# A change to a kernel

A Trainium2 kernel in raw Bass. Each change is traced through the code before it is run; then its result is given, and at the end why.

## The kernel

This version passes the check below. Parts that the changes do not touch are left out, as marked.

~~~python
import numpy as np
def build_program(nc, t, out):
    from contextlib import ExitStack
    import concourse.bass as bass
    from concourse import mybir
    f32, bf16, f16 = mybir.dt.float32, mybir.dt.bfloat16, mybir.dt.float16
    i32 = mybir.dt.int32
    ALU, ACT, AX = mybir.AluOpType, mybir.ActivationFunctionType, mybir.AxisListType
    ds = bass.ds
    P = 128
    SEQS, T = t["x"].shape
    VOCAB, DM = t["L0_tok_emb"].shape
    LAYERS, DI, NS = t["L0_tok_A_log"].shape
    K = t["L0_attn_conv_w"].shape[1]
    R = t["L0_tok_dt_proj_w"].shape[1]
    RM = t["L0_attn_W_dt"].shape[1]
    HID = t["L0_ffn_w_out"].shape[1]
    NC = DI // P
    TT = T // P
    HK = DM // 2
    ITS = LAYERS * SEQS
    MIX_TILES = 2 * NC + 1
    GROUPS = 2 * NC
    TILES = MIX_TILES + GROUPS * NS
    ROUND = 12582912.0
    TINY = 1e-30
    ctx = ExitStack()
    with ctx:
        ctx.enter_context(nc.allow_non_contiguous_dma(reason="small parameters, one element per partition"))
        used = [0]
        def sb(name, shape, dt):
            n = int(np.prod(shape[1:])) * (4 if dt in (f32, i32) else 2)
            used[0] += (n + 31) // 32 * 32
            return ctx.enter_context(nc.sbuf_tensor(name, list(shape), dt))
        def sem(name):
            return ctx.enter_context(nc.semaphore(name))
        ps = ctx.enter_context(nc.psum_tensor("ps", [P, 8, 512], f32))
        C_BANK, XR_BANK, Z_BANK, DTP_BANK = (4, 7), (5, 6, 5), (6, 6, 6), (5, 6, 5)
        def bank(i, p0=0, p1=P, n=512):
            return ps[p0:p1, i, 0:n]
# ... lines 41 to 47 left out
        W_COLS = TILES * P
        arena = sb("arena", [P, 3 * W_COLS // 2], f32)
        at = [0]
        def part(shape, dt=f32):
            n = int(np.prod(shape[1:]))
            words = n if dt == f32 else (n + 1) // 2
            a = arena[0:shape[0], at[0]:at[0] + words]
            at[0] += (words + 7) // 8 * 8
            if dt != f32:
                a = a.bitcast(dt)
            if len(shape) == 3:
                a = a.rearrange("p (a b) -> p a b", a=shape[1])
            if len(shape) == 4:
                a = a.rearrange("p (a b c) -> p a b c", a=shape[1], b=shape[2])
            return a
# ... lines 63 to 65 left out
        out_w = part([P, NC, DM])
# ... lines 67 to 78 left out
        WA = part([P, TILES, P], f16)
        WB = part([P, TILES, P], f16)
        WC = part([P, TILES, P], f16)
# ... lines 82 to 101 left out
        zs2 = sb("zs2", [P, 2, NC, T], f32)
        decay = sb("decay", [P, 2, NC, T], f32)
        dbu = sb("dbu", [P, 2, NC, T], f32)
        hs = sb("hs", [P, NC, T], f32)
        b_sb = sb("b_sb", [P, 2, T], f32)
        xr_pad = sb("xr_pad", [P, NC, K - 1 + T], f32)
        xc = sb("xc", [P, NC, T], f32)
# ... lines 109 to 114 left out
        D_tok = sb("D_tok", [P, LAYERS, NC], f32)
# ... lines 116 to 136 left out
        woutT = sb("woutT", [P, NC, DM], f32)
# ... lines 138 to 150 left out
        def w_first(q):
            return 0 if isinstance(q, int) and q == 0 else q * NS - (NS - MIX_TILES)
        assert used[0] <= 208 * 1024 - 1024, used[0]
        S = {}
        def s(name):
            if name not in S:
                S[name] = sem(name)
            return S[name]
        par_loaded, ids_loaded, gathered = s("par_loaded"), s("ids_loaded"), s("gathered")
        N_PAR = 6 * LAYERS + 6 + 8
# ... lines 161 to 163 left out
        def _(sp):
            def load(dst, src, name="par_loaded"):
                if name == "par_loaded":
                    loads[0] += 1
                sp.dma_start(dst, src).then_inc(s(name), 16)
            sp.wait_ge(s("xp_cleared"), 1)
            sp.dma_start(ids[:, :], t["x"].rearrange("b (j p) -> p (b j)", p=P)).then_inc(ids_loaded, 16)
            def tower_weights(it):
# ... lines 172 to 182 left out
                if not isinstance(it, int) or it > 0:
                    sp.wait_ge(s("out_done"), it)
                load(out_w[:, :, :], t["L0_tok_out_proj_w"][ds(lay, 1), :, :].rearrange("l (c p) n -> p (l c) n", p=P), "out_w_loaded")
            for l in range(LAYERS):
# ... lines 187 to 217 left out
            load(stage[:, NC + 4, 0:NC * RM].rearrange("p (c r) -> p c r", c=NC), t["L0_attn_W_dt"].rearrange("(c p) r -> p c r", p=P), "w_staged")
            sp.wait_ge(s("m_h_added"), SEQS)
            load(f_w1[:, :, :], t["L0_ffn_w_in"].rearrange("(a p) k -> p a k", p=P), "f_loaded")
            load(f_w2[:, :, :], t["L0_ffn_w_out"].rearrange("(a p) n -> p a n", p=HK), "f_loaded")
            load(f_g1[:, :], t["L0_ffn_g_in"].rearrange("(o k) -> o k", o=1).to_broadcast([P, DM]), "f_loaded")
            load(f_g2[:, :], t["L0_ffn_g_out"].rearrange("(o k) -> o k", o=1).to_broadcast([P, HID]), "f_loaded")
            with sp.Fori(0, SEQS) as b:
                sp.wait_ge(s("f_h_added"), b + 1)
                sp.dma_start(out[ds(b, 1)].rearrange("b (j p) k -> p (b j) k", p=P), h[:, ds(b * TT, TT), :]).then_inc(s("stored"), 16)
            sp.wait_ge(s("stored"), 16 * SEQS)
        @block.gpsimd
        def _(pool):
            g = nc.gpsimd
            def held():
                column[0] += 1
                g.tensor_tensor(scratch[:, column[0]:column[0] + 1], consts[:, 0:1], consts[:, 0:1], ALU.mult)
# ... lines 234 to 242 left out
            g.memset(ones[:, :], 1.0).then_inc(s("consts_made"), 1)
            pool.wait_ge(s("ids_clamped"), 1)
            for j in range(SEQS * TT):
                g.indirect_dma_start(out=h[:, j, :], out_offset=None, in_=t["L0_tok_emb"][:, :],
                                     in_offset=bass.IndirectOffsetOnAxis(ap=ids[:, j:j + 1], axis=0)).then_inc(gathered, 16)
            def softplus_sum(nx):
                pool.wait_ge(s("sp_logs"), nx + 1)
                g.tensor_tensor(sp_r, sp_l, sp_r, ALU.add).then_inc(s("sp_summed"), 1)
            def xdt_product(nx, par):
                pool.drain()
                pool.wait_ge(s("delta_ready"), nx + 1)
                held()
                g.tensor_tensor(xdt2[:, 0].rearrange("p c t -> p (c t)"), d_flat(par), u_flat(par), ALU.mult).then_inc(s("xdt_ready"), 1)
                pool.drain()
            def d_flat(par):
                return delta2[:, ds(par, 1), :, :].rearrange("p a c t -> p (a c t)")
            def u_flat(par):
                return u2[:, ds(par, 1), :].rearrange("p a t -> p (a t)")
            def unit(it, n):
                pool.wait_ge(s("b_copied"), NS * it + n + 1)
                if n >= 2:
                    pool.wait_ge(s("scan_done"), NS * it + n - 1)
                g.tensor_tensor(dbu[:, n % 2], xdt2[:, 0], b_sb[:, n % 2:n % 2 + 1, :].to_broadcast([P, NC, T]), ALU.mult)\
                    .then_inc(s("dbu_done"), 1)
            softplus_sum(0)
            xdt_product(0, 0)
            with pool.Fori(0, ITS - 1) as it:
                for n in range(NS - 1):
                    unit(it, n)
                softplus_sum(it + 1)
                unit(it, NS - 1)
                xdt_product(it + 1, (it + 1) & 1)
            for n in range(NS):
                unit(ITS - 1, n)
            pool.wait_ge(s("h_added"), ITS + 1)
            def scale_group(q, n):
                pool.wait_ge(s("w_rowmax"), q + 1)
                if not isinstance(q, int):
                    pool.wait_ge(s("w_low"), 8 * q - 4)
                inv = rinv[:, 0:n].rearrange("p (n o) -> p n o", o=1)
                g.tensor_tensor(scaled_a[:, 0:n, :], stage[:, 0:n, 0:P], inv.to_broadcast([P, n, P]), ALU.mult)
                for k0 in (0, DM - P):
                    last = g.tensor_tensor(scaled_b[:, 0:n, k0:k0 + DM - P], stage[:, 0:n, P:DM], inv.to_broadcast([P, n, DM - P]), ALU.mult)
                last.then_inc(s("w_scaled"), 1)
            scale_group(0, 8)
            with pool.Fori(1, GROUPS + 1) as q:
                scale_group(q, NS)
            with pool.Fori(0, SEQS) as b:
                pool.wait_ge(s("m_delta_ready"), b + 1)
                g.tensor_tensor(xdt_m, delta_m, xc[:, :, :], ALU.mult).then_inc(s("m_xdt_ready"), 1)
                pool.drain()
                for n in range(NS):
                    for c in range(NC):
                        pool.wait_ge(s("m_b_copied"), NC * (NS * b + n) + c + 1)
                        if n >= 2 and c == 0:
                            pool.wait_ge(s("m_scan_done"), NS * b + n - 1)
                        g.tensor_tensor(dbu[:, n % 2, c, :], xdt_m[:, c, :], b_m[:, c, :], ALU.mult).then_inc(s("m_dbu_done"), 1)
        @block.scalar
        def _(act):
            A = nc.scalar.activation
            def held():
                column[0] += 1
                A(scratch[:, column[0]:column[0] + 1], consts[:, 0:1], ACT.Copy)
            act.wait_ge(s("A_clamped"), 1)
            A(A_tok[:, :, :, :], A_tok[:, :, :, :], ACT.Exp)
            A(A_mix[:, :, :], A_mix[:, :, :], ACT.Exp).then_inc(s("A_exp"), 1)
            act.wait_ge(gathered, 16 * SEQS * TT)
            xn = tokbuf
            def p0(nx, b):
                for j in range(TT):
                    A(xn[:, j, 0:DM], h[:, ds(b * TT + j, 1), :].rearrange("p a k -> p (a k)"), ACT.Square, accum_out=stat[:, j:j + 1])
                act.drain()
                A(stat[:, 4:8], stat[:, 0:4], ACT.Sqrt, bias=eps5, scale=1.0 / DM).then_inc(s("rms_rooted"), 1)
            def p1(nx, b):
                act.wait_ge(s("rms_inv"), nx + 1)
                held()
                for j in range(TT):
                    last = A(xn[:, j, 0:DM], h[:, ds(b * TT + j, 1), :].rearrange("p a k -> p (a k)"), ACT.Copy, scale=stat[:, 8 + j:9 + j])
                last.then_inc(s("xn_scaled"), 1)
            def p2(nx, lay):
                act.wait_ge(s("xn_turned"), nx + 1)
                held()
                for a in range(2):
                    last = A(xnT[:, a, :], bank(5 + a, 0, HK), ACT.Copy, scale=nw_tok[:, ds(lay, 1), a])
                last.then_inc(s("xnT_ready"), 1)
            def p3(nx, c):
                act.wait_ge(s("xr_done"), NC * nx + c + 1)
                A(xr_pad[:, c, K - 1:], bank(XR_BANK[c]), ACT.Copy).then_inc(s("xr_copied"), 1)
            def p4(nx, par, c):
                act.wait_ge(s("z_done"), NC * nx + c + 1)
                held()
                A(zs2[:, ds(par, 1), c, :].rearrange("p a t -> p (a t)"), bank(Z_BANK[c]), ACT.Copy).then_inc(s("z_copied"), 1)
            def silu_u(nx, par):
                act.wait_ge(s("conv_done"), nx + 1)
                held()
                A(u2[:, ds(par, 1), :].rearrange("p a t -> p (a t)"), xc[:, :, :].rearrange("p c t -> p (c t)"), ACT.Silu).then_inc(s("u_ready"), 1)
            def silu_z(par):
                z = zs2[:, ds(par, 1), :, :].rearrange("p a c t -> p (a c t)")
                A(z, z, ACT.Silu).then_inc(s("zs_ready"), 1)
            def p5(nx, par):
                act.wait_ge(s("bc_done"), nx + 1)
                held()
                A(pieces[:, ds(par, 1), :].rearrange("p a t -> p (a t)"), bank(5), ACT.Copy).then_inc(s("pieces_high"), 1)
                A(dtT, bank(5, 0, R), ACT.Copy).then_inc(s("dt_copied"), 1)
            def p6(nx, lay, chunks):
                for c in chunks:
                    act.wait_ge(s("dtp_done"), NC * nx + c + 1)
                    held()
                    bias = dtb_tok[:, ds(lay, 1), c]
                    A(sp_e[:, c, :], bank(DTP_BANK[c]), ACT.Abs, bias=bias)
                    A(sp_r[:, c, :], bank(DTP_BANK[c]), ACT.Relu, bias=bias).then_inc(s("dtp_copied"), 1)
                if chunks[-1] != NC - 1:
                    return
                act.drain()
                A(sp_e[:, :, :], sp_e[:, :, :], ACT.Exp, scale=-1.0)
                act.drain()
                A(sp_l, sp_e[:, :, :], ACT.Ln, bias=1.0).then_inc(s("sp_logs"), 1)
            def unit(it, par, lay, n):
                if n == 0:
                    act.wait_ge(s("delta_ready"), it + 1)
                if n >= 2:
                    act.wait_ge(s("scan_done"), NS * it + n - 1)
                act.wait_ge(s("b_spread"), NS * it + n + 1)
                A(b_sb[:, n % 2, :], bank(3), ACT.Copy).then_inc(s("b_copied"), 1)
                for c in range(NC):
                    last = A(decay[:, n % 2, c, 1:], delta2[:, ds(par, 1), c, 1:].rearrange("p a t -> p (a t)"), ACT.Exp,
                             scale=A_tok[:, ds(lay, 1), c, n])
                last.then_inc(s("decay_ready"), 1)
            def exp_and_ln():
                nc.scalar.preload_act_table_set("natural_log_exp_and_others")
            p0(0, 0); p1(0, 0); p2(0, 0)
            for c in range(NC):
                p3(0, c)
            silu_u(0, 0)
            for c in range(NC):
                p4(0, 0, c)
            exp_and_ln()
            p5(0, 0); p6(0, 0, (0, 1, 2))
            with act.Fori(0, ITS - 1) as it:
                nx = it + 1
                b, lay, par, nl, npar = (it + 1) & (SEQS - 1), it // SEQS, it & 1, (it + 1) // SEQS, (it + 1) & 1
                act.wait_ge(s("h_added"), it + 1)
                held()
                p0(nx, b)
                exp_and_ln()
                for n in range(NS):
                    unit(it, par, lay, n)
                    if n == 2:
                        p1(nx, b)
                    if n == 4:
                        p2(nx, nl)
                    if n == 6:
                        p3(nx, 0)
                        p3(nx, 1)
                    if n == 7:
                        p3(nx, 2)
                    if n == 9:
                        p4(nx, npar, 0)
                        silu_u(nx, npar)
                        silu_z(par)
                        exp_and_ln()
                    if n == 11:
                        p4(nx, npar, 1)
                        p5(nx, npar)
                    if n == 12:
                        p4(nx, npar, 2)
                    if n == 13:
                        p6(nx, nl, (0, 1))
                    if n == 14:
                        p6(nx, nl, (2,))
            for n in range(NS):
                unit(ITS - 1, (ITS - 1) & 1, LAYERS - 1, n)
            silu_z((ITS - 1) & 1)
            act.wait_ge(s("h_added"), ITS + 1)
            def high_parts(q, steps):
                def tiles(W, k):
                    return W[:, ds(w_first(q) + 4 * k, 4), :].rearrange("p a o -> p (a o)")
                before = 8 * q - 4 if not isinstance(q, int) else 0
                for k in range(steps):
                    act.wait_ge(s("w_turned"), before + 2 * k + 1)
                    A(tiles(WA, k), bank(2 * k), ACT.Copy).then_inc(s("w_high"), 1)
                    act.wait_ge(s("w_turned"), before + 2 * k + 2)
                    A(tiles(WC, k), bank(2 * k + 1), ACT.Copy).then_inc(s("w_high"), 1)
            high_parts(0, 2)
            with act.Fori(1, GROUPS + 1) as q:
                high_parts(q, 4)
            act.wait_ge(s("small_turned"), 1)
            A(wresT[:, :, :], ps[0:HK, 0:2, 0:DI], ACT.Copy)
            A(woutT[:, :, :], ps[:, 2:5, 0:DM], ACT.Copy)
            A(wdtT[:, :], ps[0:RM, 5, 0:DI], ACT.Copy).then_inc(s("small_copied"), 1)
            with act.Fori(0, SEQS) as b:
                act.wait_ge(s("m_stats1"), b + 1)
                A(stat[:, 40:44], stat[:, 33:41:2], ACT.Sqrt, bias=eps5).then_inc(s("m_root1"), 1)
                act.wait_ge(s("m_stats2"), b + 1)
                A(stat[:, 40:44], stat[:, 33:41:2], ACT.Sqrt, bias=eps5).then_inc(s("m_root2"), 1)
                act.wait_ge(s("m_turned"), b + 1)
                A(hlnT[0:HK, 0:2, :], ps[0:HK, 0:2, :], ACT.Copy)
                for a in range(2):
                    A(xnf[:, a, :], bank(2 + a), ACT.Identity, scale=lnp[:, a, 0:1], bias=lnp[:, a, 1:2])
# ... lines 442 to 461 left out
                def decays(n):
                    if n >= 2:
                        act.wait_ge(s("m_scan_done"), NS * b + n - 1)
                    for c in range(NC):
                        last = A(decay[:, n % 2, c, 1:], delta_m[:, c, 1:], ACT.Exp, scale=A_mix[:, c, n:n + 1])
                    last.then_inc(s("m_decay_ready"), 1)
# ... lines 468 to 476 left out
                act.wait_ge(s("m_gated"), b + 1)
                A(sq_m, hs[:, :, :], ACT.Square).then_inc(s("m_squared"), 1)
                act.wait_ge(s("m_mean_done"), b + 1)
                A(rt_m, bank(6), ACT.Sqrt, bias=eps6, scale=1.0 / DI).then_inc(s("m_root3"), 1)
            act.wait_ge(s("f_wT_psum"), 1)
            for a in range(2):
                A(f_w1T[:, a, :], ps[0:HK, 2 * a:2 * a + 2, :].rearrange("p a b -> p (a b)"), ACT.Copy)
            A(f_w2T, ps[:, 4:6, 0:2 * DM].rearrange("p a (b n) -> p a b n", b=2), ACT.Copy).then_inc(s("f_wT_ready"), 1)
            with act.Fori(0, SEQS) as b:
                act.wait_ge(s("f_stats"), b + 1)
# ... lines 487 to 492 left out
                act.wait_ge(s("f_turned"), b + 1)
                A(f_xT, ps[0:HK, 0:2, :], ACT.Copy).then_inc(s("f_xT_ready"), 1)
                for j in range(TT):
                    act.wait_ge(s("f_up_done"), TT * b + j + 1)
# ... lines 497 to 504 left out
        def _(dve):
# ... lines 506 to 515 left out
            dve.drain()
            v.tensor_tensor(idf[:, :], idf[:, :], neg[:, :], ALU.add)
            dve.drain()
            v.tensor_scalar(idf[:, :], idf[:, :], 0.0, float(VOCAB - 1), ALU.max, ALU.min)
            dve.drain()
            v.tensor_copy(ids[:, :], idf[:, :]).then_inc(s("ids_clamped"), 1)
            dve.wait_ge(par_loaded, 16 * N_PAR)
            v.tensor_scalar(A_tok[:, :, :, :], A_tok[:, :, :, :], 81.0, None, ALU.min)
            v.tensor_scalar(A_mix[:, :, :], A_mix[:, :, :], 81.0, None, ALU.min).then_inc(s("A_clamped"), 1)
            v.tensor_reduce(sm[:, 0:1], lnr[:, 0, :], AX.X, ALU.max, apply_absolute_value=True)
            v.tensor_reduce(sm[:, 1:2], lnr[:, 1, :], AX.X, ALU.max, apply_absolute_value=True)
            dve.drain()
            v.tensor_scalar(sm[:, 2:3], sm[:, 0:1], 14.0, None, ALU.mult)
            dve.drain()
            v.tensor_tensor(sm[:, 3:4], sm[:, 2:3], sm[:, 1:2], ALU.add)
            dve.drain()
            v.tensor_scalar(sm[:, 4:5], sm[:, 3:4], 1.0 / 16, TINY, ALU.mult, ALU.max)
            dve.drain()
            v.reciprocal(sm[:, 5:6], sm[:, 4:5])
            dve.drain()
            v.tensor_scalar(lnp[:, :, :], lnp[:, :, :], sm[:, 5:6], None, ALU.mult)
            dve.wait_ge(s("A_exp"), 1)
            v.tensor_scalar(A_tok[:, :, :, :], A_tok[:, :, :, :], -1.0, None, ALU.mult)
            v.tensor_scalar(A_mix[:, :, :], A_mix[:, :, :], -1.0, None, ALU.mult)
            dve.wait_ge(s("ident_made"), 1)
            v.tensor_copy(ident_b[:, :], ident[:, :]).then_inc(s("h_added"), 1)
            def flat(buf, par):
                return buf[:, ds(par, 1), :, :].rearrange("p a c t -> p (a c t)")
            def p1(nx):
                dve.wait_ge(s("rms_rooted"), nx + 1)
                v.reciprocal(stat[:, 8:12], stat[:, 4:8]).then_inc(s("rms_inv"), 1)
            def conv(cw, cb, name, value):
                for c in range(NC):
                    v.tensor_scalar(xc[:, c, :], xr_pad[:, c, K - 1:], cw(c, K - 1), cb(c), ALU.mult, ALU.add)
                for k in range(K - 2, -1, -1):
                    dve.drain()
                    for c in range(NC):
                        last = v.scalar_tensor_tensor(xc[:, c, :], xr_pad[:, c, k:k + T], cw(c, k), xc[:, c, :], ALU.mult, ALU.add)
                last.then_inc(s(name), 1)
            def p4(nx, lay):
                dve.wait_ge(s("xr_copied"), NC * (nx + 1))
                conv(lambda c, k: cw_tok[:, ds(lay, 1), c, k], lambda c: cb_tok[:, ds(lay, 1), c], "conv_done", nx)
            def p6(nx, par):
                pc = pieces[:, ds(par, 1), :].rearrange("p a t -> p (a t)")
                dve.wait_ge(s("pieces_high"), nx + 1)
                v.tensor_tensor(r1[64:P, :], bank(5, 64, P), pc[64:P, :], ALU.subtract)
                dve.drain()
                v.tensor_copy(pc[64:P, :], r1[64:P, :])
                dve.drain()
                v.tensor_tensor(pc[96:P, :], r1[96:P, :], pc[96:P, :], ALU.subtract).then_inc(s("pieces_ready"), 1)
            def p7(nx, par):
                dve.wait_ge(s("sp_logs"), nx + 1)
                v.tensor_scalar(xc[:, :, :], sp_e[:, :, :], 1.0, -1.0, ALU.add, ALU.add)
                dve.drain()
                v.tensor_tensor(xc[:, :, :], sp_e[:, :, :], xc[:, :, :], ALU.subtract)
                dve.drain()
                dve.wait_ge(s("sp_summed"), nx + 1)
                v.tensor_tensor(flat(delta2, par), sp_r.rearrange("p c t -> p (c t)"), xc[:, :, :].rearrange("p c t -> p (c t)"), ALU.add).then_inc(s("delta_ready"), 1)
            def unit(it, n):
                dve.drain()
                dve.wait_ge(s("decay_ready"), NS * it + n + 1)
                dve.wait_ge(s("dbu_done"), NS * it + n + 1)
                v.tensor_tensor_scan(hs[:, :, :].rearrange("p c t -> p (c t)"),
                                     decay[:, n % 2].rearrange("p c t -> p (c t)"),
                                     dbu[:, n % 2].rearrange("p c t -> p (c t)"), 0.0, ALU.mult, ALU.add).then_inc(s("scan_done"), 1)
                dve.drain()
                dve.wait_ge(s("c_spread"), NS * it + n + 1)
                if n >= 2:
                    dve.wait_ge(s("summed"), NS * it + n - 1)
                cb = C_BANK[n % 2]
                v.tensor_tensor(prod[:, n % 2], hs[:, :, :], ps[:, cb:cb + 1, :].to_broadcast([P, NC, T]), ALU.mult).then_inc(s("c_used"), 1)
            def gate(it, lay, par):
                dve.wait_ge(s("summed"), NS * (it + 1))
                dve.wait_ge(s("zs_ready"), it + 1)
                uu = u2[:, ds(par, 1), :].rearrange("p a (c t) -> p (a c) t", c=NC)
                for c in range(NC):
                    v.scalar_tensor_tensor(hs[:, c, :], uu[:, c, :], D_tok[:, ds(lay, 1), c], bank(c), ALU.mult, ALU.add)
                dve.drain()
                v.tensor_tensor(hs[:, :, :], hs[:, :, :], zs2[:, ds(par, 1), :, :].rearrange("p a c t -> p (a c) t"), ALU.mult).then_inc(s("gated"), 1)
            def add_out(name, hb, value_sem, value):
                dve.wait_ge(s(value_sem), value)
                hv = hb.rearrange("p (a j) k -> p a j k", a=2)
                v.tensor_tensor(hv, hv, ps[:, 0:2, 0:2 * DM].rearrange("p a (j k) -> p a j k", j=2), ALU.add).then_inc(s(name), 1)
            def hseq(b):
                return h[:, ds(b * TT, TT), :]
            dve.wait_ge(s("rms_rooted"), 1)
            p1(0); p4(0, 0); p6(0, 0); p7(0, 0)
            with dve.Fori(0, ITS - 1) as it:
                nx, b, lay, par, nl, npar = it + 1, it & (SEQS - 1), it // SEQS, it & 1, (it + 1) // SEQS, (it + 1) & 1
                for n in range(NS):
                    unit(it, n)
                    if n == 0:
                        p1(nx)
                    if n == 7:
                        p4(nx, nl)
                    if n == 10:
                        p6(nx, npar)
                    if n == NS - 2:
                        p7(nx, npar)
                gate(it, lay, par)
                add_out("h_added", hseq(b), "out_done", it + 1)
            for n in range(NS):
                unit(ITS - 1, n)
            gate(ITS - 1, LAYERS - 1, (ITS - 1) & 1)
            add_out("h_added", hseq(SEQS - 1), "out_done", ITS)
            dve.drain()
            v.memset(rmax[:, :], 1.0)
            v.memset(stage[:, MIX_TILES - 1:MIX_TILES + 1, :], 0.0).then_inc(s("stage_cleared"), 1)
            dve.drain()
            def low_parts(q, steps):
                n, first = 4 * steps, w_first(q)
                before = 8 * q - 4 if not isinstance(q, int) else 0
                dve.wait_ge(s("w_staged"), 32 + 16 * q)
                v.tensor_reduce(rraw[:, 0:n], stage[:, 0:n, :], AX.X, ALU.max, apply_absolute_value=True)
                dve.drain()
                v.tensor_scalar(rraw[:, 0:n], rraw[:, 0:n], TINY, None, ALU.max)
                dve.drain()
                v.tensor_scalar(rmax[:, ds(first, n)], rraw[:, 0:n], sm[:, 4:5], None, ALU.mult)
                v.reciprocal(rinv[:, 0:n], rraw[:, 0:n]).then_inc(s("w_rowmax"), 1)
                def tiles(W, k, p0=0):
                    return W[p0:P, ds(first + 4 * k, 4), :].rearrange("p a o -> p (a o)")
# ... lines 637 to 646 left out
            dve.drain()
            def layer_stats(src):
                for j in range(TT):
                    v.bn_stats(stat[:, 6 * j:6 * j + 6], src(j))
                dve.drain()
                for j in range(TT):
                    last = v.bn_aggr(stat[:, 32 + 2 * j:34 + 2 * j], stat[:, 6 * j:6 * j + 6])
                return last
            with dve.Fori(0, SEQS) as b:
                def hj(j):
                    return h[:, ds(b * TT + j, 1), :].rearrange("p a k -> p (a k)")
# ... lines 658 to 691 left out
                for n in range(NS):
                    dve.drain()
                    dve.wait_ge(s("m_decay_ready"), NS * b + n + 1)
                    dve.wait_ge(s("m_dbu_done"), NC * (NS * b + n + 1))
                    v.tensor_tensor_scan(hs[:, :, :].rearrange("p c t -> p (c t)"),
                                         decay[:, n % 2].rearrange("p c t -> p (c t)"),
                                         dbu[:, n % 2].rearrange("p c t -> p (c t)"), 0.0, ALU.mult, ALU.add).then_inc(s("m_scan_done"), 1)
                    dve.drain()
                    for c in range(NC):
                        tile = MIX_TILES + (NC + c) * NS + n
                        dve.wait_ge(s("m_c_done"), NC * (NS * b + n) + c + 1)
                        v.scalar_tensor_tensor(hs[:, c, :], bank(3 + c), rmax[:, tile:tile + 1], hs[:, c, :], ALU.mult, ALU.mult).then_inc(s("m_c_used"), 1)
                    dve.drain()
                    v.tensor_tensor(y_m, y_m, hs[:, :, :], ALU.add)
                dve.drain()
                v.tensor_tensor(hs[:, :, :], y_m, zs_m, ALU.mult).then_inc(s("m_gated"), 1)
                dve.drain()
                dve.wait_ge(s("m_root3"), b + 1)
                v.reciprocal(rinv_m, rt_m)
                for c in range(NC):
                    dve.drain()
                    v.scalar_tensor_tensor(hs[:, c, :], hs[:, c, :], nw_mix[:, c:c + 1], rinv_m, ALU.mult, ALU.mult)
                dve.drain()
                dve.wait_ge(s("m_res_done"), b + 1)
                v.tensor_tensor(hs[:, :, :], hs[:, :, :], ps[:, 3:6, :], ALU.add).then_inc(s("m_mixed"), 1)
                add_out("m_h_added", hseq(b), "m_out_done", b + 1)
                dve.drain()
            dve.wait_ge(s("f_loaded"), 64)
            v.tensor_reduce(f_sc[:, 0:1], f_w1.rearrange("p a k -> p (a k)"), AX.X, ALU.add, apply_absolute_value=True)
            v.memset(f_sc[:, 1:2], 0.0)
            dve.drain()
            v.tensor_reduce(f_sc[0:HK, 1:2], f_w2.rearrange("p a k -> p (a k)"), AX.X, ALU.add, apply_absolute_value=True).then_inc(s("f_wsums"), 1)
            dve.wait_ge(s("f_wmean"), 1)
            for i, count in ((0, 2 * HID * DM), (1, HID * DM)):
                v.tensor_scalar(f_sc[:, 2 + i:3 + i], ps[:, 6, i:i + 1], 1.0 / count, 1e-5, ALU.mult, ALU.max)
            dve.drain()
            v.reciprocal(f_sc[:, 4:6], f_sc[:, 2:4])
            v.tensor_copy(fw_scale[:, 0:2], f_sc[:, 2:4])
            dve.drain()
            for q, w, i, n in ((f_q1, f_w1, 0, P), (f_q2, f_w2, 1, HK)):
                v.tensor_scalar(q, w, f_sc[0:n, 4 + i:5 + i], 1.0, ALU.mult, ALU.min)
                dve.drain()
                v.tensor_scalar(q, q, -1.0, ROUND, ALU.max, ALU.add)
                dve.drain()
                v.tensor_scalar(q, q, ROUND, None, ALU.subtract)
                dve.drain()
            dve.drain().then_inc(s("f_ternary"), 1)
            with dve.Fori(0, SEQS) as b:
                def hj(j):
                    return h[:, ds(b * TT + j, 1), :].rearrange("p a k -> p (a k)")
# ... lines 742 to 772 left out
                dve.drain()
                v.tensor_scalar(f_q, f_q, ROUND, None, ALU.subtract).then_inc(s("f_q_ready"), 1)
                for j in range(TT):
                    dve.wait_ge(s("f_silu"), TT * b + j + 1)
# ... lines 777 to 794 left out
                    dve.drain()
                    v.tensor_scalar(f_yq, f_yq, ROUND, None, ALU.subtract).then_inc(s("f_yq_ready"), 1)
                    dve.wait_ge(s("f_down_done"), TT * b + j + 1)
                    last = v.scalar_tensor_tensor(hj(j), bank(5, n=DM), f_sc[:, 5:6], hj(j), ALU.mult, ALU.add)
# ... lines 799 to 801 left out
        def _(pe):
            mm, tr = nc.tensor.matmul, nc.tensor.transpose
            def p1(nx):
                pe.wait_ge(s("xn_scaled"), nx + 1)
                for a in range(2):
                    for j in range(TT):
                        last = tr(bank(5 + a, 0, HK)[:, j * P:(j + 1) * P], tokbuf[:, j, a * HK:(a + 1) * HK], ident[:, :])
                last.then_inc(s("xn_turned"), 1)
            def in_proj(nx, half, c):
                if half == 0 and c == 0:
                    pe.wait_ge(s("xnT_ready"), nx + 1)
                    pe.wait_ge(s("in_w_loaded"), 16 * (nx + 1))
                i = half * NC + c
                if half == 0 and c == 2:
                    pe.wait_ge(s("xr_copied"), NC * nx + 1)
                if half == 1 and c == 0:
                    pe.wait_ge(s("xr_copied"), NC * nx + 2)
                if half == 1 and c > 0:
                    pe.wait_ge(s("z_copied"), NC * nx + c)
                bk = (XR_BANK, Z_BANK)[half][c]
                for a in range(2):
                    last = mm(bank(bk), in_w[:, a, i * P:(i + 1) * P], xnT[:, a, :], start=a == 0, stop=a == 1)
                last.then_inc(s(("xr_done", "z_done")[half]), 1)
            def bc_proj(nx, par):
                pe.wait_ge(s("u_ready"), nx + 1)
                pe.wait_ge(s("xr_copied"), NC * (nx + 1))
                pe.wait_ge(s("x_w_loaded"), 16 * 5 * (nx + 1))
                uu = u2[:, ds(par, 1), :].rearrange("p a (c t) -> p (a c) t", c=NC)
                for c in range(NC):
                    last = mm(bank(5), xp[:, c, :], uu[:, c, :], start=c == 0, stop=c == NC - 1)
                last.then_inc(s("bc_done"), 1)
            def delta_proj(nx, c):
                if c == 0:
                    pe.wait_ge(s("dt_copied"), nx + 1)
                    pe.wait_ge(s("pieces_ready"), nx + 1)
                if c == 1:
                    pe.wait_ge(s("z_copied"), NC * (nx + 1))
                if c == 2:
                    pe.wait_ge(s("dtp_copied"), NC * nx + 1)
                mm(bank(DTP_BANK[c]), dt_w[:, c * P:(c + 1) * P], dtT, start=True, stop=True).then_inc(s("dtp_done"), 1)
            def total(it, n):
                pe.wait_ge(s("c_used"), NS * it + n + 1)
                for c in range(NC):
                    last = mm(bank(c), ident[:, :], prod[:, n % 2, c, :], start=n == 0, stop=n == NS - 1)
                last.then_inc(s("summed"), 1)
            def pieces_of(par):
                return pieces[:, ds(par, 1), :].rearrange("p a t -> p (a t)")
            def spread_b(it, par, n):
                if n >= 1:
                    pe.wait_ge(s("b_copied"), NS * it + n)
                mm(bank(3), sel[:, n, :], pieces_of(par), start=True, stop=True).then_inc(s("b_spread"), 1)
            def spread_c(it, par, n):
                if n >= 2:
                    pe.wait_ge(s("c_used"), NS * it + n - 1)
                mm(bank(C_BANK[n % 2]), sel[:, NS + n, :], pieces_of(par), start=True, stop=True).then_inc(s("c_spread"), 1)
            def unit(it, par, n):
                if n == 0:
                    pe.wait_ge(s("pieces_ready"), it + 1)
                    spread_b(it, par, 0)
                if n + 1 < NS:
                    spread_b(it, par, n + 1)
                spread_c(it, par, n)
                if n == 1:
                    pe.wait_ge(s("h_added"), it + 1)
                if n >= 1:
                    total(it, n - 1)
            def project_out(it, w, name):
                for j in range(TT):
                    for c in range(NC):
                        last = mm(ps[:, j // 2, (j % 2) * DM:(j % 2 + 1) * DM], hs[:, c, j * P:(j + 1) * P], w[:, c, :], start=c == 0, stop=c == NC - 1)
                last.then_inc(s(name), 1)
            def tail(it):
                total(it, NS - 1)
                pe.wait_ge(s("gated"), it + 1)
                pe.wait_ge(s("out_w_loaded"), 16 * (it + 1))
                project_out(it, out_w, "out_done")
            pe.wait_ge(s("h_added"), 1)
            pe.wait_ge(s("consts_made"), 1)
            p1(0)
            for c in range(NC):
                in_proj(0, 0, c)
            bc_proj(0, 0)
            for c in range(NC):
                in_proj(0, 1, c)
            for c in range(NC):
                delta_proj(0, c)
            with pe.Fori(0, ITS - 1) as it:
                nx, par, npar = it + 1, it & 1, (it + 1) & 1
                for n in range(NS):
                    unit(it, par, n)
                    if n == 2:
                        p1(nx)
                    if n == 4:
                        in_proj(nx, 0, 0)
                        in_proj(nx, 0, 1)
                    if n == 6:
                        in_proj(nx, 0, 2)
                    if n == 7:
                        in_proj(nx, 1, 0)
                    if n == 9:
                        bc_proj(nx, npar)
                        in_proj(nx, 1, 1)
                    if n == 11:
                        in_proj(nx, 1, 2)
                    if n == 12:
                        delta_proj(nx, 0)
                        delta_proj(nx, 1)
                    if n == 14:
                        delta_proj(nx, 2)
                tail(it)
            for n in range(NS):
                unit(ITS - 1, (ITS - 1) & 1, n)
            tail(ITS - 1)
            pe.wait_ge(s("h_added"), ITS + 1)
            def turn(q, steps):
                pe.wait_ge(s("w_scaled"), q + 1)
                if not isinstance(q, int):
                    pe.wait_ge(s("w_low"), 8 * q - 4)
                for k in range(steps):
                    for i in range(4):
                        last = tr(bank(2 * k)[:, i * P:(i + 1) * P], scaled_a[:, 4 * k + i, :], ident[:, :])
                    last.then_inc(s("w_turned"), 1)
                    for i in range(4):
                        last = tr(bank(2 * k + 1)[:, i * P:(i + 1) * P], scaled_b[:, 4 * k + i, :], ident[:, :])
                    last.then_inc(s("w_turned"), 1)
            turn(0, 2)
# ... lines 928 to 931 left out
            for c in range(NC):
                for a in range(2):
                    tr(ps[0:HK, a, c * P:(c + 1) * P], stage[:, c, a * HK:(a + 1) * HK], ident[:, :])
            wo = stage[0:HK, NC:NC + 4, :].rearrange("p a k -> p (a k)").rearrange("p (a n) -> p a n", a=2)
            for c in range(NC):
                for a in range(2):
                    tr(ps[:, 2 + c, a * HK:(a + 1) * HK], wo[:, a, c * P:(c + 1) * P], ident[0:HK, 0:HK])
            for c in range(NC):
                last = tr(ps[0:RM, 5, c * P:(c + 1) * P], stage[:, NC + 4, c * RM:(c + 1) * RM], ident[:, :])
            last.then_inc(s("small_turned"), 1)
            pe.wait_ge(s("small_copied"), 1)
            def wide(out_ap, tile, m=P):
                mm(out_ap, WA[:, tile, 0:m], xh0, start=True, stop=False)
                mm(out_ap, WA[:, tile, 0:m], xl0, start=False, stop=False)
                mm(out_ap, WB[:, tile, 0:m], xh0, start=False, stop=False)
                mm(out_ap, WC[:, tile, 0:m], xh1, start=False, stop=False)
                return mm(out_ap, WC[0:DM - P, tile, 0:m], xl1, start=False, stop=True)
            with pe.Fori(0, SEQS) as b:
# ... lines 950 to 965 left out
                def b_rows(n):
                    for c in range(NC):
                        i = NC * (NS * b + n) + c
                        if n >= 1:
                            pe.wait_ge(s("m_b_copied"), i - NC + 1)
                        wide(bank(c), MIX_TILES + c * NS + n).then_inc(s("m_b_done"), 1)
                def c_rows(n):
                    for c in range(NC):
                        i = NC * (NS * b + n) + c
                        if n >= 1:
                            pe.wait_ge(s("m_c_used"), i - NC + 1)
                        wide(bank(3 + c), MIX_TILES + (NC + c) * NS + n).then_inc(s("m_c_done"), 1)
# ... lines 978 to 981 left out
                        b_rows(n + 1)
                    c_rows(n)
                pe.wait_ge(s("m_squared"), b + 1)
                for c in range(NC):
                    last = mm(bank(6), ones[:, :], sq_m[:, c, :], start=c == 0, stop=c == NC - 1)
                last.then_inc(s("m_mean_done"), 1)
                pe.wait_ge(s("m_c_used"), NC * NS * (b + 1))
                for c in range(NC):
                    for a in range(2):
                        last = mm(bank(3 + c), wresT[:, a, c * P:(c + 1) * P], hlnT[0:HK, a, :], start=a == 0, stop=a == 1)
                last.then_inc(s("m_res_done"), 1)
                pe.wait_ge(s("m_mixed"), b + 1)
                project_out(b, woutT, "m_out_done")
                pe.wait_ge(s("m_h_added"), b + 1)
            pe.wait_ge(s("f_wsums"), 1)
            mm(ps[:, 6, 0:2], ones[:, :], f_sc[:, 0:2], start=True, stop=True).then_inc(s("f_wmean"), 1)
            pe.wait_ge(s("f_ternary"), 1)
            for a in range(2):
                for r in range(2 * HID // P):
                    tr(ps[0:HK, 2 * a + r // 4, (r % 4) * P:(r % 4 + 1) * P], f_q1[:, r, a * HK:(a + 1) * HK], ident[:, :])
            for r in range(HID // P):
                for a in range(2):
                    last = tr(ps[:, 4 + r // 2, (r % 2) * DM + a * HK:(r % 2) * DM + (a + 1) * HK], f_q2[:, a, r * P:(r + 1) * P], ident[0:HK, 0:HK])
            last.then_inc(s("f_wT_psum"), 1)
            pe.wait_ge(s("f_wT_ready"), 1)
            with pe.Fori(0, SEQS) as b:
                pe.wait_ge(s("f_q_ready"), b + 1)
                for a in range(2):
                    for j in range(TT):
                        last = tr(ps[0:HK, a, j * P:(j + 1) * P], f_q[:, j, a * HK:(a + 1) * HK], ident[:, :])
                last.then_inc(s("f_turned"), 1)
                pe.wait_ge(s("f_xT_ready"), b + 1)
                for j in range(TT):
                    for half in range(2):
                        for a in range(2):
                            last = mm(bank(2 + half), f_xT[:, a, j * P:(j + 1) * P], f_w1T[:, a, half * HID:(half + 1) * HID], start=a == 0, stop=a == 1)
                    last.then_inc(s("f_up_done"), 1)
                    pe.wait_ge(s("f_yq_ready"), TT * b + j + 1)
# ... lines 1020 to 1026 left out
def kernel(**inputs):
# ... lines 1028 to 1032 left out
    for name, value in inputs.items():
        a = np.ascontiguousarray(value)
        arrays["in_" + name] = a
        views[name] = nc.dram_tensor("in_" + name, a.shape, mybir.dt.from_np(a.dtype), kind="ExternalInput").ap()
    shape = tuple(inputs["x"].shape) + (inputs["L0_tok_emb"].shape[1],)
    out = nc.dram_tensor("out", shape, mybir.dt.float32, kind="ExternalOutput").ap()
# ... lines 1039 to 1041 left out
~~~

## The check

Each version is built for the chip and then run in the instruction-level simulator with its race detector on. The run must end, and the outputs must be finite and agree with the reference within bounds. A version can fail by a data race, a semaphore race, a deadlock, NaN or inf, wrong values, a read of memory that it has not written, or a refusal by the build. The simulator fills memory that was never written with NaN and refuses most reads of bytes that still belong to an earlier tile.

## Change 1, to the kernel above

~~~diff
--- before.py
+++ after.py
@@ -266,15 +266,19 @@
                     .then_inc(s("dbu_done"), 1)
             softplus_sum(0)
             xdt_product(0, 0)
+            unit(0, 0)
+            unit(0, 1)
             with pool.Fori(0, ITS - 1) as it:
-                for n in range(NS - 1):
+                for n in range(2, NS - 1):
                     unit(it, n)
                 softplus_sum(it + 1)
                 unit(it, NS - 1)
                 xdt_product(it + 1, (it + 1) & 1)
-            for n in range(NS):
+                unit(it + 1, 0)
+                unit(it + 1, 1)
+            for n in range(2, NS):
                 unit(ITS - 1, n)
-            pool.wait_ge(s("h_added"), ITS + 1)
+            pool.wait_ge(s("h_added"), ITS + 2)
             def scale_group(q, n):
                 pool.wait_ge(s("w_rowmax"), q + 1)
                 if not isinstance(q, int):
@@ -378,6 +382,8 @@
                 p4(0, 0, c)
             exp_and_ln()
             p5(0, 0); p6(0, 0, (0, 1, 2))
+            unit(0, 0, 0, 0)
+            unit(0, 0, 0, 1)
             with act.Fori(0, ITS - 1) as it:
                 nx = it + 1
                 b, lay, par, nl, npar = (it + 1) & (SEQS - 1), it // SEQS, it & 1, (it + 1) // SEQS, (it + 1) & 1
@@ -385,7 +391,7 @@
                 held()
                 p0(nx, b)
                 exp_and_ln()
-                for n in range(NS):
+                for n in range(2, NS):
                     unit(it, par, lay, n)
                     if n == 2:
                         p1(nx, b)
@@ -410,10 +416,12 @@
                         p6(nx, nl, (0, 1))
                     if n == 14:
                         p6(nx, nl, (2,))
-            for n in range(NS):
+                unit(nx, npar, nl, 0)
+                unit(nx, npar, nl, 1)
+            for n in range(2, NS):
                 unit(ITS - 1, (ITS - 1) & 1, LAYERS - 1, n)
             silu_z((ITS - 1) & 1)
-            act.wait_ge(s("h_added"), ITS + 1)
+            act.wait_ge(s("h_added"), ITS + 2)
             def high_parts(q, steps):
                 def tiles(W, k):
                     return W[:, ds(w_first(q) + 4 * k, 4), :].rearrange("p a o -> p (a o)")
@@ -539,6 +547,7 @@
             v.tensor_scalar(A_mix[:, :, :], A_mix[:, :, :], -1.0, None, ALU.mult)
             dve.wait_ge(s("ident_made"), 1)
             v.tensor_copy(ident_b[:, :], ident[:, :]).then_inc(s("h_added"), 1)
+            dve.drain().then_inc(s("h_added"), 1)
             def flat(buf, par):
                 return buf[:, ds(par, 1), :, :].rearrange("p a c t -> p (a c t)")
             def p1(nx):
@@ -589,22 +598,24 @@
                 dve.wait_ge(s("zs_ready"), it + 1)
                 uu = u2[:, ds(par, 1), :].rearrange("p a (c t) -> p (a c) t", c=NC)
                 for c in range(NC):
-                    v.scalar_tensor_tensor(hs[:, c, :], uu[:, c, :], D_tok[:, ds(lay, 1), c], bank(c), ALU.mult, ALU.add)
-                dve.drain()
-                v.tensor_tensor(hs[:, :, :], hs[:, :, :], zs2[:, ds(par, 1), :, :].rearrange("p a c t -> p (a c) t"), ALU.mult).then_inc(s("gated"), 1)
-            def add_out(name, hb, value_sem, value):
+                    v.scalar_tensor_tensor(xc[:, c, :], uu[:, c, :], D_tok[:, ds(lay, 1), c], bank(c), ALU.mult, ALU.add)
+                dve.drain()
+                v.tensor_tensor(xc[:, :, :], xc[:, :, :], zs2[:, ds(par, 1), :, :].rearrange("p a c t -> p (a c) t"), ALU.mult).then_inc(s("gated"), 1)
+            def add_out(name, hb, value_sem, value, b0):
                 dve.wait_ge(s(value_sem), value)
                 hv = hb.rearrange("p (a j) k -> p a j k", a=2)
-                v.tensor_tensor(hv, hv, ps[:, 0:2, 0:2 * DM].rearrange("p a (j k) -> p a j k", j=2), ALU.add).then_inc(s(name), 1)
+                v.tensor_tensor(hv, hv, ps[:, b0:b0 + 2, 0:2 * DM].rearrange("p a (j k) -> p a j k", j=2), ALU.add).then_inc(s(name), 1)
             def hseq(b):
                 return h[:, ds(b * TT, TT), :]
             dve.wait_ge(s("rms_rooted"), 1)
             p1(0); p4(0, 0); p6(0, 0); p7(0, 0)
+            unit(0, 0)
+            unit(0, 1)
             with dve.Fori(0, ITS - 1) as it:
                 nx, b, lay, par, nl, npar = it + 1, it & (SEQS - 1), it // SEQS, it & 1, (it + 1) // SEQS, (it + 1) & 1
-                for n in range(NS):
+                for n in range(2, NS):
                     unit(it, n)
-                    if n == 0:
+                    if n == 2:
                         p1(nx)
                     if n == 7:
                         p4(nx, nl)
@@ -612,12 +623,15 @@
                         p6(nx, npar)
                     if n == NS - 2:
                         p7(nx, npar)
+                unit(nx, 0)
                 gate(it, lay, par)
-                add_out("h_added", hseq(b), "out_done", it + 1)
-            for n in range(NS):
+                unit(nx, 1)
+                add_out("h_added", hseq(b), "out_done", it + 1, 5)
+            for n in range(2, NS):
                 unit(ITS - 1, n)
+            dve.drain()
             gate(ITS - 1, LAYERS - 1, (ITS - 1) & 1)
-            add_out("h_added", hseq(SEQS - 1), "out_done", ITS)
+            add_out("h_added", hseq(SEQS - 1), "out_done", ITS, 5)
             dve.drain()
             v.memset(rmax[:, :], 1.0)
             v.memset(stage[:, MIX_TILES - 1:MIX_TILES + 1, :], 0.0).then_inc(s("stage_cleared"), 1)
@@ -714,7 +728,7 @@
                 dve.drain()
                 dve.wait_ge(s("m_res_done"), b + 1)
                 v.tensor_tensor(hs[:, :, :], hs[:, :, :], ps[:, 3:6, :], ALU.add).then_inc(s("m_mixed"), 1)
-                add_out("m_h_added", hseq(b), "m_out_done", b + 1)
+                add_out("m_h_added", hseq(b), "m_out_done", b + 1, 0)
                 dve.drain()
             dve.wait_ge(s("f_loaded"), 64)
             v.tensor_reduce(f_sc[:, 0:1], f_w1.rearrange("p a k -> p (a k)"), AX.X, ALU.add, apply_absolute_value=True)
@@ -855,26 +869,41 @@
                     pe.wait_ge(s("c_used"), NS * it + n - 1)
                 mm(bank(C_BANK[n % 2]), sel[:, NS + n, :], pieces_of(par), start=True, stop=True).then_inc(s("c_spread"), 1)
             def unit(it, par, n):
-                if n == 0:
-                    pe.wait_ge(s("pieces_ready"), it + 1)
-                    spread_b(it, par, 0)
                 if n + 1 < NS:
                     spread_b(it, par, n + 1)
                 spread_c(it, par, n)
-                if n == 1:
-                    pe.wait_ge(s("h_added"), it + 1)
                 if n >= 1:
                     total(it, n - 1)
-            def project_out(it, w, name):
+            def begin(it, par):
+                pe.wait_ge(s("pieces_ready"), it + 1)
+                spread_b(it, par, 0)
+                spread_b(it, par, 1)
+                spread_c(it, par, 0)
+                spread_c(it, par, 1)
+                spread_b(it, par, 2)
+            def project_out(src, w, name, b0):
                 for j in range(TT):
                     for c in range(NC):
-                        last = mm(ps[:, j // 2, (j % 2) * DM:(j % 2 + 1) * DM], hs[:, c, j * P:(j + 1) * P], w[:, c, :], start=c == 0, stop=c == NC - 1)
+                        last = mm(ps[:, b0 + j // 2, (j % 2) * DM:(j % 2 + 1) * DM], src[:, c, j * P:(j + 1) * P], w[:, c, :], start=c == 0, stop=c == NC - 1)
                 last.then_inc(s(name), 1)
-            def tail(it):
+            def tail(it, npar):
+                nx = it + 1
+                if npar is not None:
+                    pe.wait_ge(s("pieces_ready"), nx + 1)
+                    spread_b(nx, npar, 0)
                 total(it, NS - 1)
-                pe.wait_ge(s("gated"), it + 1)
-                pe.wait_ge(s("out_w_loaded"), 16 * (it + 1))
-                project_out(it, out_w, "out_done")
+                if npar is not None:
+                    spread_b(nx, npar, 1)
+                    spread_c(nx, npar, 0)
+                    spread_c(nx, npar, 1)
+                pe.wait_ge(s("gated"), nx)
+                if npar is not None:
+                    spread_b(nx, npar, 2)
+                    total(nx, 0)
+                    spread_c(nx, npar, 2)
+                pe.wait_ge(s("out_w_loaded"), 16 * nx)
+                pe.wait_ge(s("dtp_copied"), NC * (nx if npar is None else nx + 1))
+                project_out(xc, out_w, "out_done", 5)
             pe.wait_ge(s("h_added"), 1)
             pe.wait_ge(s("consts_made"), 1)
             p1(0)
@@ -885,11 +914,17 @@
                 in_proj(0, 1, c)
             for c in range(NC):
                 delta_proj(0, c)
+            begin(0, 0)
+            total(0, 0)
+            spread_c(0, 0, 2)
             with pe.Fori(0, ITS - 1) as it:
                 nx, par, npar = it + 1, it & 1, (it + 1) & 1
-                for n in range(NS):
+                spread_b(it, par, 3)
+                total(it, 1)
+                for n in range(3, NS):
                     unit(it, par, n)
-                    if n == 2:
+                    if n == 3:
+                        pe.wait_ge(s("h_added"), it + 2)
                         p1(nx)
                     if n == 4:
                         in_proj(nx, 0, 0)
@@ -908,11 +943,13 @@
                         delta_proj(nx, 1)
                     if n == 14:
                         delta_proj(nx, 2)
-                tail(it)
-            for n in range(NS):
+                tail(it, npar)
+            spread_b(ITS - 1, (ITS - 1) & 1, 3)
+            total(ITS - 1, 1)
+            for n in range(3, NS):
                 unit(ITS - 1, (ITS - 1) & 1, n)
-            tail(ITS - 1)
-            pe.wait_ge(s("h_added"), ITS + 1)
+            tail(ITS - 1, None)
+            pe.wait_ge(s("h_added"), ITS + 2)
             def turn(q, steps):
                 pe.wait_ge(s("w_scaled"), q + 1)
                 if not isinstance(q, int):
@@ -991,7 +1028,7 @@
                         last = mm(bank(3 + c), wresT[:, a, c * P:(c + 1) * P], hlnT[0:HK, a, :], start=a == 0, stop=a == 1)
                 last.then_inc(s("m_res_done"), 1)
                 pe.wait_ge(s("m_mixed"), b + 1)
-                project_out(b, woutT, "m_out_done")
+                project_out(hs, woutT, "m_out_done", 0)
                 pe.wait_ge(s("m_h_added"), b + 1)
             pe.wait_ge(s("f_wsums"), 1)
             mm(ps[:, 6, 0:2], ones[:, :], f_sc[:, 0:2], start=True, stop=True).then_inc(s("f_wmean"), 1)
~~~

### Trace

1. Hunks in order.
- Pool: units 0 and 1 of each iteration move to the end of the previous trip; final `h_added` wait becomes ITS+2.
- Act prologue: adds `unit(0,0,0,0)`, `unit(0,0,0,1)` (reads `A_tok`, `delta2`, bank 3; writes `b_sb`, `decay`).
- Act loop: n starts at 2; `unit(nx,..,0/1)` closes the trip; final wait ITS+2. The trip-start wait `h_added >= it+1` is unchanged.
- DVE: adds `dve.drain().then_inc(h_added, 1)`.
- DVE `gate` writes `xc` instead of `hs`; `add_out` takes bank base 5 (tower) or 0 (mixer); `p1(nx)` moves to n==2; units nx,0 and nx,1 surround `gate`.
- PE: `begin`, new `tail`, `project_out(xc, ..., 5)` into banks 5 and 6; the wait `h_added >= it+2` precedes `p1(nx)` at n==3.

Sizes: NC=3 (three-entry bank tuples), TT=4, NS=16 (`turn(q,4)` covers 16 tiles).

2. `h_added` values. The `ident_b` copy gives 1, the drain gives 2, and `add_out` of iteration k gives k+3. The final value is ITS+2, which matches the three final waits. PE at n==3 waits it+2, which is `add_out(it-1)`. That frees banks 5 and 6 before `p1(nx)` transposes into them.

3. The negation of `A_tok`. DVE runs `tensor_scalar(A_tok, A_tok, -1.0, ...)` with no increment of its own. Act now reads `A_tok` as `scale` in `unit(0,0,0,0)`, before any `h_added` wait. Is the read ordered?
- It waits `delta_ready >= 1`, given by the last instruction of DVE `p7(0,0)`.
- `p7` has two `dve.drain()` calls before that add, all after the negation in DVE program order.
- The Trainium skill, "PSUM — Partial Sum Buffer", states that a drain waits for the engine to go fully idle. The negation is complete before `delta_ready` rises.

4. Act's trip-start wait is `h_added >= it+1`. Before the change it meant `add_out(it-1)`. It now means the following.
- it=0: value 1, the `ident_b` copy. The drain's increment follows on the same engine.
- it=1: value 2, the drain.
- it=2: value 3, `add_out(0)`. In general it means `add_out(it-2)`.

What does `p0(nx, b)` need?
- It reads `h` of sequence `(it+1)&(SEQS-1)`, last written by `add_out(it+1-SEQS)`. That is covered when SEQS >= 3. SEQS is not printed. If SEQS were 2, `add_out(it-1)` writes the same rows and follows DVE `unit(it,1)`, which act does not wait for, so the read would be unordered.
- It writes `tokbuf` and `stat[0:8]`. The earlier readers, PE `p1` and DVE `p1`, were seen through `xn_turned` and `rms_inv` in the previous trip.

All increments of `h_added` come from DVE in queue order, so each threshold names one increment.

5. Semaphore counts per iteration.
- `spread_b`: 0, 1, 2 in `tail` or `begin`, 3 at trip start, 4..15 from units 3..14. That is sixteen, in order.
- `spread_c`: 0, 1, 2, then 3..15.
- `total`: 0 in `tail`, 1 at trip start, 2..14 from units, 15 in `tail`.
- Act, pool and DVE each run 16 units in order.

The counts match all waits.

6. Bank 3. `spread_b(nx,0)` has no `b_copied` wait. Is act's copy for (it,15) finished? PE has only waited `b_copied >= 16it+15` (copy 14) in `spread_b(it,15)`. The following waits come before `tail`.
- Unit 15 has `spread_c(15)`, which waits `c_used >= 16it+14`, and `total(14)`, which waits `c_used >= 16it+15`, the product of DVE unit 14. That implies `dbu_done` 14, hence copy 14 only.
- `pieces_ready >= nx+1` comes from DVE at n==10.
- PE at n==14 runs `delta_proj(nx,2)`, which waits `dtp_copied >= 3nx+1`, given by act at n==13.

In the old code `spread_b(nx,0)` came after `total(it,15)`. That waited `c_used` 16, which implies `dbu_done` 16 and so `b_copied` 16. In the new `tail`, `spread_b(nx,0)` comes before `total(it,15)`, so that link is gone.

7. Is there another chain from copy 15 to the product of DVE unit 14?
- DVE order: unit 14 (scan, product giving `c_used` 15), then `p7(nx)`, then unit 15. The product precedes `p7`.
- Unit 14 waits `decay_ready >= 16it+15`, which is act's unit 14, and `dbu_done` of pool unit 14, which waits `b_copied` 15, that is copy 14.
- Act order: unit 14, `p6(nx,(2,))`, unit 15. Copy 15 waits `scan_done >= 16it+14` and `b_spread >= 16it+16`.

No wait on PE up to `spread_b(nx,0)` is downstream of act's unit 15.

8. Trip it=0 with numbers.
- PE writes bank 3 with `spread_b(0,15)` in unit 14, so `b_spread` = 16.
- PE then runs `delta_proj(1,2)`. Act runs `p6(1,(2,))`: Abs, Relu, drain, Exp, drain, Ln over `[P,3,512]`. Only after that does it run `A(b_sb[:, 1, :], bank(3), Copy)`.
- Meanwhile PE runs unit 15. With `c_used` = 15 and `pieces_ready` = 2 it issues `spread_b(1,0)` into bank 3 with `start=True`.

The PE write and the act read of bank 3 are unordered. The same Trainium skill page states that two engines on one bank and quadrant collide without arbitration. If PE comes first, `b_sb[:,1]` receives row 0 of the next iteration. This happens in every loop trip, first at the end of trip 0.

9. Remaining places.
- Banks 4 and 7: `spread_c(nx,0)` and `spread_c(nx,1)` have no wait, but follow `total(it,15)`, which waits `c_used` 16it+16. Both products have been read.
- Banks 0–2: `total(nx,0)` with `start` follows `gated >= nx`, so `gate` has read them. In the prologue they are unused before.
- `xc`: `p7(nx)` reads it, then the drains in units 15 and (nx,0) precede `gate`'s write. Act's `silu_u` read is behind `pieces_high`. The next `conv` write follows `add_out`, which waits `out_done`.
- Banks 5 and 6 in `project_out`: `dtp_copied >= 3(nx+1)` covers act's `p6` reads.
- `prod[:,0]` in DVE unit (nx,0): the reader `total(it,14)` was not waited for, since unit 15 waits `summed >= 16it+14` (total 13). DVE does wait `c_spread >= 16nx+1`, from a matmul issued after totals 14 and 15, and the Trainium skill, "TensorE: Matmul & The Clock Gate", states that matmuls complete in program order. Unit (nx,1) follows `gate`'s `summed` wait.
- `decay` and `dbu` slot 0 for (nx,0): the reader is scan 14. Act waits `delta_ready >= nx+1` from `p7`, after the drain following scan 14.
- Slot 1 for (nx,1): act waits `b_spread` from `spread_b(nx,1)`, which follows `total(it,15)` and so scan 15. Pool inherits this through `b_copied`.
- Deadlock: `gate` comes after DVE unit (nx,0), which needs `c_spread` (nx,0), issued before PE waits `gated`. `spread_c(nx,2)` waits `c_used` 16nx+1, already given. `add_out` follows unit (nx,1), whose inputs precede the `gated` wait. No cycle appears.
- `tower_weights` is partly left out; its waits are not judged.

10. Weighing. Counts agree and no deadlock or illegal operand shows. The missing order on bank 3, between act's copy of (it,15) and `spread_b(nx,0)`, holds on every schedule and is met at the end of trip 0, ahead of the SEQS-dependent question of step 4 and of any output comparison. The forecast is a data race on PSUM bank 3.

Verdict before the run: it fails with a data race (chance of passing: 5 in 100).

### Result

The version failed with a data race.

~~~text
PsumBankConflict: PSUM bank conflict (core 0): Activation READ(ps) and the earlier PE WRITE(ps) both use PSUM bank 3, partitions 0-31, and nothing orders them: the earlier instruction is PE instruction #130 and engine Activation is only synchronized with PE instructions through #125.
Prior Instruction I-3945 :  PE Matmult out=[dt.float32@ps_set+1536:[[4096, 128], [1, 512]]] in=[dt.bfloat16@arena_set:R[PE_tmp_3943][[39552, 128], [1, 512]], dt.bfloat16@arena_set+5760:[[39552, 128], [1, 128]]] start_tensor_calc=True stop_tensor_calc=True tile_size=(128, 128) tile_position=(0, 0)  update:S[b_spread]++1
Current Instruction I-1353 : ACT Activation wait:S[b_spread]>=R[Activation_tmp_1350] out=[dt.float32@b_sb_set+512:[[1024, 128], [1, 512]]] in=[dt.float32@ps_set+1536:[[4096, 128], [1, 512]], 0, 1, 0] func=ActivationFunctionType.Copy  update:S[b_copied]++1
~~~

## Trying a fix

Steps 6 to 8 found this fault: PE #130's bank 3 write, raising `b_spread`, is `spread_b(nx, npar, 0)` in `tail`; Activation's read is the slot 1 copy (`b_sb_set+512`) of (it,15), synchronized with PE only through #125. PE must await that copy, `b_copied` at `NS * nx`.

~~~diff
--- before.py
+++ after.py
@@ -891,4 +891,5 @@
                 if npar is not None:
                     pe.wait_ge(s("pieces_ready"), nx + 1)
+                    pe.wait_ge(s("b_copied"), NS * nx)
                     spread_b(nx, npar, 0)
                 total(it, NS - 1)
~~~

The wait for 16(it+1) copies orders bank 3's reader before its next write. It should not deadlock: act's unit 15 needs `b_spread` 16it+16, scan 13 and `delta_proj(nx, 2)`, all issued or reachable before `tail`. The prologue needs no such wait, since bank 3 is fresh. The main risk is step 4's hidden second fault if SEQS is 2; left-out waits on `h_added` are a smaller one. Chance of passing: 82 in 100.

The patched version passed the check.

The pass confirms that ordering `spread_b(nx, npar, 0)` behind Activation's copy removes the conflict, and the check found no deadlock or second fault at the checked sizes; the patched version was not run on a chip. It cures the fault. The added wait gives up only overlap that was unsafe, and `total(it, NS - 1)` already implied that copy through `c_used`. Moving the `spread_b` behind that `total` should also mend it.

## Why change 1 failed

The deciding rule is in the Trainium skill, "PSUM — Partial Sum Buffer": accesses by two engines to one bank and quadrant must be ordered by a semaphore. Before the change, `total(it, NS - 1)` preceded the next `spread_b` and supplied that order through `c_used`, `dbu_done` and `b_copied`.

On a chip, an overlap could raise `PSUM_COLLISION` with wrong reads, and an earlier matmul would put the next iteration's row 0 in `b_sb`.

The trace in hindsight. Steps 6 to 8 decided it, and they hold: they found the lost chain through `total(it, NS - 1)` and placed the conflict at the end of trip 0.

Step 1 took NS=16 from "`turn(q,4)`", a call that is not printed; the printed `high_parts(q, 4)` agrees with 16.

Step 4 left a doubt on the unprinted SEQS, conditional on SEQS being 2. The patched version keeps Activation's `h_added >= it + 1` wait, and the check reports no race on `h` there.

`tower_weights` was left unjudged in step 9; the patched version passed with it unchanged.

To carry over. When a PSUM write that has no wait of its own, such as the `n == 0` case of a helper guarded by `if n >= 1`, is moved earlier, list the waits that it no longer follows. Where one of them implied that the bank's last reader had finished, check that a wait still ahead of the write implies it too, or add one.
